# A change to a kernel

A Trainium2 kernel in raw Bass. Each change is traced through the code before it is run; then its result is given, and at the end why.

## The inputs

The reference program's inputs, by name, type and shape:

~~~text
x: float32 [6250, 128]
src: int32 [100000]
dst: int32 [100000]
edge_attr_16: float32 [100000, 16]
edge_type_8: int32 [100000]
edge_weight1: float32 [100000, 1]
L0_gnn_W_l: float32 [128, 128]
L0_gnn_b_l: float32 [128]
L0_gnn_W_r: float32 [128, 128]
L1_gnn_weight: float32 [8, 128, 128]
L1_gnn_bias: float32 [128]
L2_gnn_W: float32 [5, 256, 256]
L2_gnn_w_ih: float32 [768, 256]
L2_gnn_w_hh: float32 [768, 256]
L2_gnn_b_ih: float32 [768]
L2_gnn_b_hh: float32 [768]
L2_gnn_l0_w: float32 [256, 384]
L2_gnn_l0_b: float32 [256]
L2_gnn_l1_w: float32 [128, 256]
L2_gnn_l1_b: float32 [128]
L3_gnn_eW1: float32 [272, 128]
L3_gnn_eb1: float32 [128]
L3_gnn_eW2: float32 [128, 128]
L3_gnn_eb2: float32 [128]
L3_gnn_nW1: float32 [256, 128]
L3_gnn_nb1: float32 [128]
L3_gnn_nW2: float32 [128, 128]
L3_gnn_nb2: float32 [128]
~~~

## The kernel

This version passes the check below. Parts that the changes do not touch are left out, as marked.

~~~python
from contextlib import ExitStack
import concourse.bass as bass
from concourse import mybir
F32 = mybir.dt.float32
I32 = mybir.dt.int32
ALU = mybir.AluOpType
ACT = mybir.ActivationFunctionType
AX = mybir.AxisListType
D = 128
LANES = 125
TILES = 50
NODES = LANES * TILES
PAIRS = TILES // 2
PAIR = 2 * LANES
EDGE_COLS = 800
# ... lines 16 to 26 stand in the diff
REC2 = 2 + ATTR
STATE = 2 * D
GATES = 3 * STATE
LN_EPS = 1e-5
NORM_EPS = 1e-12
class Steps:
    def __init__(self, eng, sem, start=0):
        self.eng, self.sem, self.done = eng, sem, start
    def __call__(self, ins):
        ins.then_inc(self.sem, 1)
        self.done = self.done + 1
        self.eng.wait_ge(self.sem, self.done)
def semaphores(nc, c):
    made = []
    def clear():
        nc.clear_and_free_semaphores(made)
        nc.all_engine_barrier()
    def sem(name):
        made.append(nc.alloc_semaphore(name))
        return made[-1]
    c.callback(clear)
    return sem
def tables(nc, c):
    def dram(name, shape, dt=F32):
        return nc.dram_tensor(f"{name}_table", shape, dt, kind="Internal").ap()
    return dict(
# ... lines 53 to 57 left out
        rel=dram("rel", (NODES * RELS, D)),
        state=dram("state", (NODES, STATE)),
        xcol=dram("xcol", (NODES, D)),
    )
def constants(nc, K):
    with ExitStack() as c:
        sem = semaphores(nc, c)
# ... lines 65 to 67 left out
        block = c.enter_context(nc.Block())
# ... lines 69 to 81 left out
        def _(dve):
            dve.wait_ge(made, 2)
            dve.tensor_copy(K["iota_row"][:], iota_i[:]).then_inc(cast, 1)
            dve.tensor_copy(K["chunk_no"][:], chunk_i[:]).then_inc(cast, 1)
def sort_edges(nc, K, T, scattered, src, dst, edge_attr, edge_type, edge_weight):
    with ExitStack() as c:
        def sb(name, shape, dt=F32):
            return c.enter_context(nc.sbuf_tensor(name, shape, dt))
        sem = semaphores(nc, c)
# ... lines 91 to 124 left out
        issued, passed = sem("issued"), sem("passed")
        block = c.enter_context(nc.Block())
# ... lines 127 to 198 left out
        def _(pe):
            for k in range(2):
                pe.wait_ge(hist_done, k + 1)
                pe.matmul(count_ps[0:L, 0, 0:TILES], K["before"][0:L, 0:L], hist[:], start=True, stop=True)
                pe.matmul(count_ps[:, 1, 0:TILES], K["ones"][0:L, :], hist[:], start=True, stop=True)\
                    .then_inc(counted, 1)
# ... lines 205 to 227 left out
                    step(dve.tensor_scalar(tmp[:], bucket[:], K["iota_row"][0:L, bass.ds(t, 1)], 0.0,
                                           ALU.is_equal, ALU.add, accum_out=hist[:, bass.ds(t, 1)]))
# ... lines 230 to 235 left out
                step(dve.tensor_tensor_scan(chunks_end[:], K["ones"][:, 0:TILES], chunks[:], 0.0, ALU.mult, ALU.add))
# ... lines 237 to 248 left out
                    step(dve.tensor_scalar(tmp[:], bucket[:], K["iota_row"][0:L, bass.ds(t, 1)], None, ALU.is_equal))
# ... lines 250 to 263 left out
def load_slots(nc, K, T):
    with ExitStack() as c:
        loaded = semaphores(nc, c)("slots_loaded")
        block = c.enter_context(nc.Block())
        @block.sync
        def _(sp):
            sp.dma_start(K["rec"][:, 0:CHUNKS, :].rearrange("p q w -> p (q w)"),
                         T["slots1"].rearrange("(p q) w -> p (q w)", p=128)).then_inc(loaded, 16)
            for k in (1, 2):
                sp.dma_start(K[f"tile{k}"][:], T[f"tile_of_chunk{k}"][0:CHUNKS]
                             .rearrange("(a q) -> a q", a=1)).then_inc(loaded, 16)
            sp.wait_ge(loaded, 48)
class GatherSems:
    def __init__(self, make, row_in, name):
        self.name = name
        def sem(n):
            return make(f"{name}_{n}")
        self.idx_staged = sem("idx_staged")
        self.issued = sem("issued")
        self.row_in = row_in
        self.onehot = sem("onehot")
        self.masked = sem("masked")
        self.summed = sem("summed")
        self.psum_free = sem("psum_free")
        self.zeroed = sem("zeroed")
        self.started = sem("started")
def gather_sum(nc, K, S, rnd, table, word, width, by_row=False, weighted=False, count=False):
    NPS = 4
    onehot, rows, idx = K["onehot"], K["rows"], K["idx"]
    agg, rec = K["agg"], K["rec"]
    halves = width // D
    agg_t = agg[:, 0:halves * NODES].rearrange("p (s n) -> p s n", s=halves)
# ... lines 296 to 332 stand in the diff
                        pe.matmul(p[0:LANES, 2 * LANES:2 * LANES + 1], oh, K["ones"][:, 0:1], start=True, stop=True)
                    if by_row:
                        pe.matmul(p[0:LANES, 0:D], oh, rows[:, r, 0:D], start=True, stop=True)\
                            .then_inc(S.summed, 1)
                    else:
                        for s in range(halves):
                            last = pe.matmul(p[:, s * LANES:(s + 1) * LANES], rows[:, r, s * D:(s + 1) * D], oh,
                                             start=True, stop=True)
                        last.then_inc(S.summed, 1)
        @block.vector
        def _(dve):
            def build(chunk, h, n):
                lanes = rec[:, bass.ds(chunk, HALF), 1:2].to_broadcast([128, HALF, LANES])
                oh = onehot[:, h, :, :]
                ins = dve.tensor_tensor(oh, K["iota_row"][:, None, 0:LANES].to_broadcast([128, HALF, LANES]),
                                        lanes, ALU.is_equal)
                if weighted:
                    ins.then_inc(S.masked, 1)
                    dve.wait_ge(S.masked, n)
                    ins = dve.tensor_tensor(oh, oh, rec[:, bass.ds(chunk, HALF), 3:4]
                                            .to_broadcast([128, HALF, LANES]), ALU.mult)
                ins.then_inc(S.onehot, 1)
            dve.memset(agg[:], 0.0).then_inc(S.zeroed, 1)
            if count:
# ... lines 357 to 373 stand in the diff
                                              p[0:LANES, 2 * LANES:2 * LANES + 1], ALU.add)
                        if by_row:
                            a = agg[0:LANES, bass.ds(tile * D, D)]
                            dve.tensor_tensor(a, a, p[0:LANES, 0:D], ALU.add).then_inc(S.psum_free, 1)
                        else:
                            a = agg_t[:, :, bass.ds(tile * LANES, LANES)]
                            dve.tensor_tensor(a, a, p[:, 0:halves * LANES]
                                              .rearrange("p (s n) -> p s n", s=halves), ALU.add)\
                                .then_inc(S.psum_free, 1)
# ... lines 383 to 386 left out
ROWS_A, ROWS_B = 0, TILES * D
# ... lines 388 to 406 left out
def deviation(act, K, g, norm):
    act.wait_ge(norm.var_ok, g + 1)
    act.activation(norm.std[:], norm.mean_var[:, :, 1], ACT.Sqrt, bias=K["eps"][0:LANES, :]).then_inc(norm.std_ok, 1)
LN_STEPS = 3
def phase(nc, name):
    c = ExitStack()
    def sb(n, shape, dt=F32):
        return c.enter_context(nc.sbuf_tensor(f"{name}_{n}", shape, dt))
    make = semaphores(nc, c)
    def sem(n):
        return make(f"{name}_{n}")
    def bank(n):
        return c.enter_context(nc.psum_tensor(f"{name}_{n}", [128, 512], F32))
    return c, sb, sem, bank
def layer0_nodes(nc, K, T, x, w_l, b_l, w_r, rel_weight):
    c, sb, sem, bank = phase(nc, "l0")
# ... lines 423 to 434 left out
        loaded, step_s, ss_ok, norm_ok = sem("loaded"), sem("step"), sem("ss_ok"), sem("norm_ok")
# ... lines 436 to 442 left out
        block = c.enter_context(nc.Block())
# ... lines 444 to 571 left out
def layer1_nodes(nc, K, T, bias):
    c, sb, sem, bank = phase(nc, "l1")
    with c:
# ... lines 575 to 578 left out
        loaded, step_s = sem("loaded"), sem("step")
        x2_ok, x2_kept = sem("x2_ok"), sem("x2_kept")
        tr_ok, tr_free = sem("tr_ok"), sem("tr_free")
        block = c.enter_context(nc.Block())
        sums = rows_of(K["agg"], ROWS_A)
        rows = rows_of(K["state"], ROWS_B)
        @block.sync
        def _(sp):
            sp.dma_start(bias_all[:], bias.rearrange("(a f) -> a f", a=1).to_broadcast([LANES, D]))\
                .then_inc(loaded, 16)
        @block.gpsimd
        def _(pool):
            pool.sem_inc(x2_kept, 1)
            with pool.Fori(0, PAIRS) as g:
                pool.wait_ge(x2_ok, g + 1)
                pool.tensor_copy(rows[:, bass.ds(g * 2, 2), :], x2[:]).then_inc(x2_kept, 1)
        @block.tensor
        def _(pe):
            pe.sem_inc(tr_ok, 1)
            with pe.Fori(0, PAIRS) as g:
                pe.wait_ge(x2_ok, g + 1)
                pe.wait_ge(tr_free, g + 1)
                for j in range(2):
                    last = pe.transpose(tr[:, j * LANES:(j + 1) * LANES], x2[:, j, :], K["ident"][0:LANES, 0:LANES])
                last.then_inc(tr_ok, 1)
        @block.scalar
        def _(act):
            act.sem_inc(tr_free, 1)
            with act.Fori(0, PAIRS) as g:
                deviation(act, K, g, norm)
                act.wait_ge(tr_ok, g + 2)
                act.copy(K["state"][:, bass.ds(g * PAIR, PAIR)], tr[:, 0:PAIR]).then_inc(tr_free, 1)
# ... lines 611 to 625 left out
def first_state(nc, K, T):
    c, sb, sem, bank = phase(nc, "fs")
    with c:
        stored, cleared = sem("stored"), sem("cleared")
        zeros = sb("zeros", [LANES, 10 * D])
        block = c.enter_context(nc.Block())
        rows = rows_of(K["state"], ROWS_B)
        @block.sync
        def _(sp):
            state = T["state"].rearrange("(p t) w -> p t w", p=LANES)
            sp.dma_start(T["x2"].rearrange("(p t) f -> p t f", p=LANES), rows).then_inc(stored, 16)
            sp.dma_start(state[:, :, 0:D], rows).then_inc(stored, 16)
            sp.wait_ge(cleared, 1)
            for q in range(5):
                sp.dma_start(state[:, q * 10:(q + 1) * 10, D:STATE], zeros[:].rearrange("p (t f) -> p t f", t=10))\
                    .then_inc(stored, 16)
            sp.wait_ge(stored, 16 * 7)
        @block.vector
        def _(dve):
            dve.memset(zeros[:], 0.0).then_inc(cleared, 1)
            dve.wait_ge(stored, 16 * 7)
            dve.memset(K["state"][:, NODES:2 * NODES], 0.0).then_inc(cleared, 1)
def gated_weights(nc, K, w_ih, w_hh, b_ih, b_hh, l0_w, l1_w):
    c, sb, sem, bank = phase(nc, "gw")
    with c:
# ... lines 651 to 661 left out
        loaded, tr_ok, tr_used = sem("loaded"), sem("tr_ok"), sem("tr_used")
        block = c.enter_context(nc.Block())
        @block.sync
        def _(sp):
            for (name, w, t), r in zip(plan, raw):
                sp.dma_start(r[:], w.rearrange("(q p) k -> p q k", p=128)).then_inc(loaded, 16)
            with nc.allow_non_contiguous_dma(reason="a few biases by partition"):
                for b, r in zip((b_ih, b_hh), b_raw):
                    sp.dma_start(r[:], b.rearrange("(q p) -> p q", p=128)).then_inc(loaded, 16)
        @block.tensor
        def _(pe):
            pe.wait_ge(loaded, 16 * 6)
            for n, (src, _) in enumerate(jobs):
                if n >= 2:
                    pe.wait_ge(tr_used, n - 1)
                pe.transpose(tr[n % 2][:, 0:128], src, K["ident"][:]).then_inc(tr_ok, 1)
        @block.scalar
        def _(act):
            for n, (_, dst) in enumerate(jobs):
                act.wait_ge(tr_ok, n + 1)
                act.copy(dst, tr[n % 2][:, 0:128]).then_inc(tr_used, 1)
        @block.vector
        def _(dve):
            dve.wait_ge(loaded, 16 * 6)
            dve.tensor_tensor(K["b_rz"][:], b_raw[0][:, 0:4], b_raw[1][:, 0:4], ALU.add)
            dve.tensor_copy(K["b_n"][:, 0, :], b_raw[0][:, 4:6])
            dve.tensor_copy(K["b_n"][:, 1, :], b_raw[1][:, 4:6])
class WeightSems:
    def __init__(self, make):
        def sem(n):
            return make(f"cw_{n}")
        self.loaded, self.tr_ok, self.wt_ok, self.prod_ok = sem("loaded"), sem("tr_ok"), sem("wt_ok"), sem("prod_ok")
def combined_weight(nc, K, S, rnd, w):
    c, sb, sem, bank = phase(nc, "cw")
# ... lines 696 to 700 left out
        block = c.enter_context(nc.Block())
        N3 = GATES // 2
        @block.sync
        def _(sp):
            sp.dma_start(raw[:], w[bass.ds(rnd, 1), :, :].rearrange("a (s p) m -> p (a s) m", p=128))\
                .then_inc(S.loaded, 16)
# ... lines 707 to 722 left out
        def _(act):
            act.wait_ge(S.tr_ok, rnd + 1)
            act.copy(wt[:].rearrange("p m s -> p (m s)"), tr[:]).then_inc(S.wt_ok, 1)
            act.wait_ge(S.prod_ok, rnd + 1)
            for s in range(2):
                act.copy(K["w_comb"][:, s, 0:N3], prod[2 * s][:, 0:N3])
        @block.vector
        def _(dve):
            dve.wait_ge(S.prod_ok, rnd + 1)
            for s in range(2):
                dve.tensor_copy(K["w_comb"][:, s, N3:GATES], prod[2 * s + 1][:, 0:N3])
class GateSems:
    def __init__(self, make):
        def sem(n):
            return make(f"gru_{n}")
        self.r_ps, self.z_ps, self.n_ps, self.h_ps = sem("r_ps"), sem("z_ps"), sem("n_ps"), sem("h_ps")
        self.r_ok, self.z_ok = sem("r_ok"), sem("z_ok")
        self.t_ok, self.u_ok, self.n_ok = sem("t_ok"), sem("u_ok"), sem("n_ok")
        self.step, self.new_ok = sem("step"), sem("new_ok")
        self.kept, self.tr_ok, self.row_ok = sem("kept"), sem("tr_ok"), sem("row_ok")
        self.row_free, self.stored = sem("row_free"), sem("stored")
def gated_update(nc, K, T, S, rnd):
    c, sb, sem, bank = phase(nc, "gru")
    with c:
# ... lines 747 to 749 left out
        block = c.enter_context(nc.Block())
# ... lines 751 to 757 left out
        def _(pe):
# ... lines 759 to 781 left out
            def rows(g):
# ... lines 783 to 796 left out
        def _(act):
# ... lines 798 to 807 left out
            def rows(g):
# ... lines 809 to 819 left out
        def _(dve):
            step = Steps(dve, S.step)
            with dve.Fori(0, PAIRS) as g:
# ... lines 823 to 839 left out
                dve.wait_ge(S.tr_ok, credit + g + 1)
# ... lines 841 to 843 left out
        def _(pool):
            pool.sem_inc(S.kept, 1)
            with pool.Fori(0, PAIRS) as g:
                pool.wait_ge(S.new_ok, base + g + 1)
                pool.tensor_copy(state[:, :, bass.ds(g * PAIR, PAIR)], new[:]).then_inc(S.kept, 1)
        @block.sync
        def _(sp):
            table = T["state"].rearrange("(p t) w -> p t w", p=LANES)
            sp.sem_inc(S.row_free, 1)
            with sp.Fori(0, PAIRS) as g:
                sp.wait_ge(S.row_ok, credit + g + 2)
# ... lines 855 to 865 stand in the diff
        colrow = sb("colrow", [LANES, 2, D])
        norm = Norm(sb, sem)
        xt_ps, hid_ps, y_ps, x3t_ps, proj_ps = (bank(n) for n in ("xt_ps", "hid_ps", "y_ps", "x3t_ps", "proj_ps"))
        loaded, staged, step_s = sem("loaded"), sem("staged"), sem("step")
        xt_ps_ok, xt_ok, hid_ps_ok, hid_ok, y_ps_ok, y_used = (
            sem("xt_ps_ok"), sem("xt_ok"), sem("hid_ps_ok"), sem("hid_ok"), sem("y_ps_ok"), sem("y_used"))
        x3_ok, x3_kept, x3t_ps_ok, x3t_ok = sem("x3_ok"), sem("x3_kept"), sem("x3t_ps_ok"), sem("x3t_ok")
        proj_ps_ok, proj_ok, col_free, stored = sem("proj_ps_ok"), sem("proj_ok"), sem("col_free"), sem("stored")
# ... lines 874 to 880 stand in the diff
            with nc.allow_non_contiguous_dma(reason="a few biases by partition"):
                sp.dma_start(b0[:], l0_b.rearrange("(q p) -> p q", p=128)).then_inc(loaded, 16)
# ... lines 883 to 888 stand in the diff
                sp.dma_start(T["xcol"].rearrange("(p t) f -> p t f", p=LANES)[:, bass.ds(g * 2, 2), :], colrow[:])\
                    .then_inc(stored, 16)
                sp.wait_ge(stored, g * 16 + 16)
                sp.sem_inc(col_free, 1)
        @block.gpsimd
        def _(pool):
            def stage(g):
                pool.tensor_copy(xs[:], rows[:, bass.ds(g * 2, 2), :]).then_inc(staged, 1)
            pool.wait_ge(loaded, LOADED)
            pool.sem_inc(x3_kept, 1)
            stage(0)
            with pool.Fori(0, PAIRS - 1) as g:
# ... lines 901 to 903 left out
                pool.tensor_copy(rows[:, bass.ds(g * 2, 2), :], x3[:]).then_inc(x3_kept, 1)
            pool.wait_ge(x3_ok, PAIRS)
            pool.tensor_copy(rows[:, TILES - 2:TILES, :], x3[:]).then_inc(x3_kept, 1)
        @block.tensor
        def _(pe):
            def front(g):
# ... lines 910 to 915 left out
                pe.wait_ge(hid_ok, g + 1)
# ... lines 917 to 921 left out
                last.then_inc(hid_ps_ok, 1)
            def middle(g):
                pe.wait_ge(hid_ok, g + 2)
# ... lines 925 to 930 left out
            def back(g):
                pe.wait_ge(x3_ok, g + 1)
                for j in range(2):
                    last = pe.transpose(x3t_ps[:, j * LANES:(j + 1) * LANES], x3[:, j, :],
                                        K["ident"][0:LANES, 0:LANES])
                last.then_inc(x3t_ps_ok, 1)
# ... lines 937 to 944 stand in the diff
            front(0)
            middle(0)
            with pe.Fori(0, PAIRS - 1) as g:
                front(g + 1)
# ... lines 949 to 952 left out
        def _(act):
            def front(g):
                act.wait_ge(xt_ps_ok, g + 1)
                act.copy(xt[:], xt_ps[:, 0:PAIR]).then_inc(xt_ok, 1)
                act.wait_ge(hid_ps_ok, g + 1)
                for s in range(2):
                    last = act.activation(hid[:, s, :], hid_ps[:, s * PAIR:(s + 1) * PAIR], ACT.Relu,
                                          bias=b0[:, s:s + 1])
                last.then_inc(hid_ok, 1)
            def back(g):
                act.wait_ge(x3t_ps_ok, g + 2)
                act.copy(x3t[:], x3t_ps[:, 0:PAIR]).then_inc(x3t_ok, 1)
# ... lines 965 to 968 left out
                act.copy(colrow[:], proj[:, :, 1, :]).then_inc(proj_ok, 1)
            act.wait_ge(loaded, LOADED)
            act.sem_inc(hid_ok, 1)
# ... lines 972 to 981 left out
        def _(dve):
            step = Steps(dve, step_s)
            dve.wait_ge(loaded, LOADED)
            dve.sem_inc(y_used, 1)
            with dve.Fori(0, PAIRS) as g:
                step.done = g * (2 + LN_STEPS)
                dve.wait_ge(y_ps_ok, g + 1)
                step(dve.tensor_tensor(y[:], y_ps[0:LANES, 0:2 * D].rearrange("p (j f) -> p j f", j=2),
                                       b1[:, None, :].to_broadcast([LANES, 2, D]), ALU.add))
                dve.sem_inc(y_used, 1)
                step(dve.scalar_tensor_tensor(y[:], y[:], 0.0, rows[:, bass.ds(g * 2, 2), :], ALU.max, ALU.add))
                dve.wait_ge(x3_kept, g + 1)
# ... lines 994 to 1054 stand in the diff
                for q in range(DEEP):
# ... lines 1056 to 1174 stand in the diff
    with c:
        w1, w2 = sb("w1", [D, 2, D]), sb("w2", [D, D])
        b1, b2 = sb("b1", [D, 1]), sb("b2", [LANES, D])
        xs, xt, hid = sb("xs", [LANES, 2, D]), sb("xt", [D, PAIR]), sb("hid", [D, PAIR])
        y = sb("y", [LANES, 2, D])
# ... lines 1180 to 1184 left out
        xt_ps, hid_ps, y_ps = bank("xt_ps"), bank("hid_ps"), bank("y_ps")
        loaded, staged, step_s = sem("loaded"), sem("staged"), sem("step")
        xt_ps_ok, xt_ok, hid_ps_ok, hid_ok, y_ps_ok, y_used = (
            sem("xt_ps_ok"), sem("xt_ok"), sem("hid_ps_ok"), sem("hid_ok"), sem("y_ps_ok"), sem("y_used"))
        var_ok, std_ok, part_ok, stored, passed = (sem("var_ok"), sem("std_ok"), sem("part_ok"), sem("stored"),
                                                   sem("passed"))
        block = c.enter_context(nc.Block())
        rows = rows_of(K["agg"], ROWS_A)
        sums = K["state"]
        @block.sync
        def _(sp):
            for k in range(2):
                sp.dma_start(w1[:, k, :], n_w1[k * D:(k + 1) * D, :]).then_inc(loaded, 16)
            sp.dma_start(w2[:], n_w2).then_inc(loaded, 16)
            sp.dma_start(b1[:], n_b1.rearrange("(p a) -> p a", a=1)).then_inc(loaded, 16)
            sp.dma_start(b2[:], n_b2.rearrange("(a f) -> a f", a=1).to_broadcast([LANES, D])).then_inc(loaded, 16)
            for q in range(PARTS):
                t = slice(q * TILES // PARTS, (q + 1) * TILES // PARTS)
                sp.wait_ge(part_ok, q + 1)
                sp.dma_start(out.rearrange("(p t) f -> p t f", p=LANES)[:, t, :], rows[:, t, :]).then_inc(stored, 16)
            sp.wait_ge(stored, 16 * PARTS)
        @block.gpsimd
        def _(pool):
            pool.sem_inc(y_kept, 1)
            pool.tensor_copy(xs[:], rows[:, 0:2, :]).then_inc(staged, 1)
            with pool.Fori(0, PAIRS - 1) as g:
                pool.wait_ge(hid_ps_ok, g + 1)
# ... lines 1212 to 1286 left out
def gnn(nc, x, src, dst, edge_attr_16, edge_type_8, edge_weight1, L0_gnn_W_l, L0_gnn_b_l, L0_gnn_W_r,
# ... lines 1288 to 1290 left out
    with ExitStack() as c:
        K = {}
# ... lines 1293 to 1295 left out
        T = tables(nc, c)
        buffers(("ident", [128, 128]), ("iota_row", [128, 128]), ("ones", [128, 128]), ("before", [128, 128]),
                ("chunk_no", [128, TILE_COLS]), ("eps", [128, 1]), ("rec", [128, PAD_CHUNKS, REC1]),
                ("tile1", [1, CHUNKS], I32), ("tile2", [1, CHUNKS], I32))
        constants(nc, K)
        def sems(name, n):
            return [c.enter_context(nc.semaphore(f"{name}{r}")) for r in range(n)]
        sort_edges(nc, K, T, [sems("scattered1_", RING), sems("scattered2_", RING)], src, dst, edge_attr_16, edge_type_8, edge_weight1)
        load_slots(nc, K, T)
        buffers(("agg", [128, 2 * TILES * D]), ("state", [128, 2 * TILES * D]))
        with ExitStack() as g:
# ... lines 1307 to 1332 stand in the diff
        "L2_gnn_l0_w", "L2_gnn_l0_b", "L2_gnn_l1_w", "L2_gnn_l1_b", "L3_gnn_eW1", "L3_gnn_eb1", "L3_gnn_eW2",
        "L3_gnn_eb2", "L3_gnn_nW1", "L3_gnn_nb1", "L3_gnn_nW2", "L3_gnn_nb2"]
_OUTS = [((NODES, D), "float32")]
def kernel(**inputs):
# ... lines 1337 to 1353 left out
~~~

## The check

Each version is built for the chip and then run in the instruction-level simulator with its race detector on. The run must end, and the outputs must be finite and agree with the reference within bounds. A version can fail by a data race, a semaphore race, a deadlock, NaN or inf, wrong values, a read of memory that it has not written, or a refusal by the build. The simulator fills memory that was never written with NaN and refuses most reads of bytes that still belong to an earlier tile.

## Change 1, to the kernel above

~~~diff
--- before.py
+++ after.py
@@ -16,11 +16,14 @@
 RELS = 8
 ATTR = 16
 HALF = 4
-RING = 2 * HALF
+RING = 8
+G_HALVES = 4
+G_RING = G_HALVES * HALF
 SLOT = 128
-CHUNKS = -(-((LANES * EDGE_COLS + TILES * (SLOT - 1)) // SLOT) // RING) * RING
-TURNS = CHUNKS // RING
-DEEP = 4
+CHUNKS = -(-((LANES * EDGE_COLS + TILES * (SLOT - 1)) // SLOT) // (8 * HALF)) * 8 * HALF
+TURNS = CHUNKS // G_RING
+DEEP = 8
+FETCH = 4
 PAD_CHUNKS = CHUNKS + HALF
 TILE_COLS = 7
 REC1 = 4
@@ -296,37 +299,36 @@
     with ExitStack() as c:
         prod = [c.enter_context(nc.psum_tensor(f"{S.name}_prod{b}", [128, 512], F32)) for b in range(NPS)]
         block = c.enter_context(nc.Block())
-        s_base = rnd * (CHUNKS + RING)
+        s_base = rnd * (CHUNKS + G_RING)
         f_base = rnd * (CHUNKS + NPS)
-        z_base = rnd * 1
         @block.scalar
         def _(act):
-            act.wait_ge(S.summed, s_base + RING)
+            act.wait_ge(S.summed, s_base + G_RING)
             act.sem_inc(S.started, 1)
             with act.Fori(0, TURNS) as i:
-                for h in range(2):
-                    act.wait_ge(S.summed, s_base + i * RING + (h * HALF + HALF))
+                for h in range(G_HALVES):
+                    act.wait_ge(S.summed, s_base + i * G_RING + (h * HALF + HALF))
                     act.copy(idx[:, h * HALF:h * HALF + HALF],
-                             rec[:, bass.ds(i * RING + h * HALF, HALF), word]).then_inc(S.idx_staged, 1)
+                             rec[:, bass.ds(i * G_RING + h * HALF, HALF), word]).then_inc(S.idx_staged, 1)
         @block.gpsimd
         def _(pool):
             with pool.Fori(0, TURNS) as i:
-                for r in range(RING):
+                for r in range(G_RING):
                     if r % HALF == 0:
-                        pool.wait_ge(S.idx_staged, rnd * (TURNS * 2) + i * 2 + (r // HALF + 1))
+                        pool.wait_ge(S.idx_staged, (rnd * TURNS + i) * G_HALVES + (r // HALF + 1))
                         pool.sem_inc(S.issued, 1)
                     pool.indirect_dma_start(
                         out=rows[:, r, 0:width], out_offset=None, in_=table,
-                        in_offset=bass.IndirectOffsetOnAxis(ap=idx[:, r:r + 1], axis=0)).then_inc(S.row_in[r], 16)
+                        in_offset=bass.IndirectOffsetOnAxis(ap=idx[:, r:r + 1], axis=0)).then_inc(S.row_in[r // HALF], 16)
         @block.tensor
         def _(pe):
-            pe.sem_inc(S.summed, RING)
+            pe.sem_inc(S.summed, G_RING)
             with pe.Fori(0, TURNS) as i:
-                for r in range(RING):
+                for r in range(G_RING):
                     if r % HALF == 0:
-                        pe.wait_ge(S.onehot, rnd * (TURNS * 2 + 1) + i * 2 + (r // HALF + 1))
-                    pe.wait_ge(S.row_in[r], (rnd * TURNS + i) * 16 + 16)
-                    pe.wait_ge(S.psum_free, f_base + i * RING + (r + 1))
+                        pe.wait_ge(S.onehot, rnd * (TURNS * G_HALVES + 1) + i * G_HALVES + (r // HALF + 1))
+                        pe.wait_ge(S.row_in[r // HALF], (rnd * TURNS + i) * (16 * HALF) + 16 * HALF)
+                    pe.wait_ge(S.psum_free, f_base + i * G_RING + (r + 1))
                     p = prod[r % NPS]
                     oh = onehot[:, r // HALF, r % HALF, :]
                     if count:
@@ -357,17 +359,17 @@
                 dve.memset(K["cnt"][:], 0.0).then_inc(S.zeroed, 1)
             dve.sem_inc(S.psum_free, NPS)
             build(0, 0, 1)
-            dve.wait_ge(S.zeroed, z_base + (2 if count else 1))
+            dve.wait_ge(S.zeroed, rnd + (2 if count else 1))
             dve.sem_inc(S.started, 1)
             with dve.Fori(0, TURNS) as i:
-                for h in range(2):
-                    dve.wait_ge(S.summed, s_base + i * RING + (h * HALF + RING))
-                    build(i * RING + (h * HALF + HALF), 1 - h, i * 2 + (h + 2))
+                for h in range(G_HALVES):
+                    dve.wait_ge(S.summed, s_base + i * G_RING + ((h + 1) * HALF))
+                    build(i * G_RING + (h * HALF + HALF), (h + 1) % G_HALVES, i * G_HALVES + (h + 2))
                     for r in range(h * HALF, h * HALF + HALF):
-                        tile = dve.value_load(K["tile1"][0:1, bass.ds(i * RING + r, 1)],
+                        tile = dve.value_load(K["tile1"][0:1, bass.ds(i * G_RING + r, 1)],
                                               min_val=0, max_val=TILES - 1)
-                        dve.wait_ge(S.summed, s_base + i * RING + (r + RING + 1))
-                        dve.wait_ge(S.psum_free, f_base + i * RING + (r + NPS))
+                        dve.wait_ge(S.summed, s_base + i * G_RING + (r + G_RING + 1))
+                        dve.wait_ge(S.psum_free, f_base + i * G_RING + (r + NPS))
                         p = prod[r % NPS]
                         if count:
                             dve.tensor_tensor(K["cnt"][:, bass.ds(tile, 1)], K["cnt"][:, bass.ds(tile, 1)],
@@ -855,11 +857,12 @@
                 sp.dma_start(table[:, bass.ds(g * 2, 2), :], row[:]).then_inc(S.stored, 16)
                 sp.wait_ge(S.stored, (base + g) * 16 + 16)
                 sp.sem_inc(S.row_free, 1)
-def layer2_nodes(nc, K, T, l0_b, l1_b, e_w1):
+def layer2_nodes(nc, K, T, l0_b, l1_b, e_w1, e_b1):
     c, sb, sem, bank = phase(nc, "l2")
     with c:
         b0, b1 = sb("b0", [128, 2]), sb("b1", [LANES, D])
         w_edge = sb("w_edge", [D, 2, D])
+        b_edge = sb("b_edge", [1, D])
         xs, xt = sb("xs", [LANES, 2, D]), sb("xt", [D, PAIR])
         hid = sb("hid", [D, 2, PAIR])
         y, x3, x3t = sb("y", [LANES, 2, D]), sb("x3", [LANES, 2, D]), sb("x3t", [D, PAIR])
@@ -874,7 +877,7 @@
         block = c.enter_context(nc.Block())
         rows, source_rows = rows_of(K["agg"], ROWS_A), rows_of(K["agg"], ROWS_B)
         state = transposed(K["state"], 2)
-        LOADED = 16 * 5
+        LOADED = 16 * 6
         @block.sync
         def _(sp):
             sp.dma_start(rows, T["x2"].rearrange("(p t) f -> p t f", p=LANES)).then_inc(loaded, 16)
@@ -883,6 +886,7 @@
             sp.dma_start(b1[:], l1_b.rearrange("(a f) -> a f", a=1).to_broadcast([LANES, D])).then_inc(loaded, 16)
             for k in range(2):
                 sp.dma_start(w_edge[:, k, :], e_w1[k * D:(k + 1) * D, :]).then_inc(loaded, 16)
+            sp.dma_start(b_edge[:], e_b1.rearrange("(a f) -> a f", a=1)).then_inc(loaded, 16)
             sp.sem_inc(col_free, 1)
             with sp.Fori(0, PAIRS) as g:
                 sp.wait_ge(proj_ok, g + 2)
@@ -937,8 +941,11 @@
                 pe.wait_ge(x3t_ok, g + 1)
                 pe.wait_ge(proj_ok, g + 1)
                 for j in range(2):
-                    last = pe.matmul(proj_ps[0:LANES, j * 2 * D:(j + 1) * 2 * D], x3t[:, j * LANES:(j + 1) * LANES],
-                                     w_edge[:].rearrange("p k f -> p (k f)"), start=True, stop=True)
+                    v = x3t[:, j * LANES:(j + 1) * LANES]
+                    at_source, at_dest = (proj_ps[0:LANES, (2 * j + k) * D:(2 * j + k + 1) * D] for k in range(2))
+                    pe.matmul(at_source, v, w_edge[:, 0, :], start=True, stop=False)
+                    pe.matmul(at_source, K["ones"][0:1, 0:LANES], b_edge[:], start=False, stop=True)
+                    last = pe.matmul(at_dest, v, w_edge[:, 1, :], start=True, stop=True)
                 last.then_inc(proj_ps_ok, 1)
             pe.wait_ge(loaded, LOADED)
             pe.sem_inc(x3t_ps_ok, 1)
@@ -994,61 +1001,68 @@
                 dve.wait_ge(x3t_ps_ok, g + 1)
                 layer_norm(dve, step, g, x3, y, norm)
                 dve.sem_inc(x3_ok, 1)
-def edge_mlp(nc, K, T, row_in, e_w1, e_b1, e_w2, e_b2):
+def edge_mlp(nc, K, T, row_in, e_w1, e_w2, e_b2):
     c, sb, sem, bank = phase(nc, "l3")
     with c:
         HALVES = CHUNKS // HALF
-        W = HALF * SLOT
-        w_attr, w2, b1, b2 = sb("w_attr", [ATTR, D]), sb("w2", [D, D]), sb("b1", [D, 1]), sb("b2", [128, D])
+        W = HALF * D
+        LEAD = 3
+        w_attr = sb("w_attr", [HALF * REC2, W])
+        w2, b2 = sb("w2", [D, D]), sb("b2", [128, D])
         slots = sb("slots", [128, DEEP, HALF, REC2])
-        idx = sb("idx", [128, DEEP * HALF], I32)
-        gathered = sb("gathered", [128, DEEP * HALF, D])
+        idx = sb("idx", [128, FETCH * HALF], I32)
+        gathered = sb("gathered", [128, FETCH, W])
         onehot = sb("onehot", [128, DEEP, HALF, LANES])
-        source = sb("source", [LANES, 2, HALF, D])
-        onehot_t, attr_t = sb("onehot_t", [LANES, 2, W]), sb("attr_t", [ATTR, 2, W])
-        hid, pre, msg = sb("hid", [D, 2, W]), sb("pre", [128, W]), sb("msg", [128, 2, W])
-        onehot_ps, attr_ps, hid_ps, msg_ps, sum_ps = (bank(n) for n in ("onehot_ps", "attr_ps", "hid_ps", "msg_ps",
-                                                                        "sum_ps"))
+        onehot_t, slots_t = sb("onehot_t", [LANES, 2, HALF * SLOT]), sb("slots_t", [HALF * REC2, 2, SLOT])
+        pre1, hid, hid_t = sb("pre1", [128, W]), sb("hid", [128, 2, W]), sb("hid_t", [D, 2, HALF * SLOT])
+        pre2, msg = sb("pre2", [128, W]), sb("msg", [128, 2, W])
+        onehot_ps, slots_ps, hid_ps, hid_t_ps, msg_ps, sum_ps = (
+            bank(n) for n in ("onehot_ps", "slots_ps", "hid_ps", "hid_t_ps", "msg_ps", "sum_ps"))
         loaded, zeroed = sem("loaded"), sem("zeroed")
         slots_in = [sem(f"slots_in{q}") for q in range(DEEP)]
-        idx_ok, issued = sem("idx_ok"), sem("issued")
-        onehot_ok, source_ok = sem("onehot_ok"), sem("source_ok")
-        tr_ok, tr_used = sem("tr_ok"), sem("tr_used")
-        hid_ps_ok, hid_ok, msg_ps_ok, pre_ok, msg_ok = (sem("hid_ps_ok"), sem("hid_ok"), sem("msg_ps_ok"),
-                                                        sem("pre_ok"), sem("msg_ok"))
+        idx_ok, issued, onehot_ok = sem("idx_ok"), sem("issued"), sem("onehot_ok")
+        tr_ps_ok, tr_ok = sem("tr_ps_ok"), sem("tr_ok")
+        hid_ps_ok, pre1_ok, hid_ok = sem("hid_ps_ok"), sem("pre1_ok"), sem("hid_ok")
+        hid_t_ps_ok, hid_t_ok = sem("hid_t_ps_ok"), sem("hid_t_ok")
+        msg_ps_ok, pre2_ok, msg_ok = sem("msg_ps_ok"), sem("pre2_ok"), sem("msg_ok")
         sum_ok, added = sem("sum_ok"), sem("added")
         block = c.enter_context(nc.Block())
         source_rows = rows_of(K["agg"], ROWS_B)
         sums = K["state"]
         def number(i, off):
             return off if i is None else i * DEEP + off
-        def turn(i, off):
-            return off // DEEP if i is None else i + off // DEEP
         def run(eng, step):
-            for j in range(-2, DEEP):
+            for j in range(-LEAD, DEEP):
                 step(None, j)
             with eng.Fori(0, HALVES // DEEP - 2) as i:
                 for q in range(DEEP):
                     step(i, DEEP + q)
-            for j in range(HALVES - DEEP, HALVES + 2):
+            for j in range(HALVES - DEEP, HALVES + LEAD):
                 step(None, j)
         def exists(i, off):
             return i is not None or 0 <= off < HALVES
         def wait_half(eng, s, i, off):
             if i is not None or off >= 0:
                 eng.wait_ge(s, number(i, off) + 1)
+        def wait_slots(eng, i, off):
+            turn = off // DEEP if i is None else i + off // DEEP
+            eng.wait_ge(slots_in[off % DEEP], turn * 16 + 16)
+        def tile_of(eng, i, off, k):
+            return eng.value_load(K["tile2"][0:1, bass.ds(number(i, off) * HALF + k, 1)],
+                                  min_val=0, max_val=TILES - 1)
         @block.sync
         def _(sp):
-            sp.dma_start(w_attr[:], e_w1[2 * D:2 * D + ATTR, :]).then_inc(loaded, 16)
+            sp.wait_ge(zeroed, 2)
+            for k in range(HALF):
+                sp.dma_start(w_attr[k * REC2 + 2:(k + 1) * REC2, k * D:(k + 1) * D], e_w1[2 * D:2 * D + ATTR, :])\
+                    .then_inc(loaded, 16)
             sp.dma_start(w2[:], e_w2).then_inc(loaded, 16)
-            sp.dma_start(b1[:], e_b1.rearrange("(p a) -> p a", a=1)).then_inc(loaded, 16)
             sp.dma_start(b2[:], e_b2.rearrange("(a f) -> a f", a=1).to_broadcast([128, D])).then_inc(loaded, 16)
             table = T["slots2"].rearrange("(p q) w -> p q w", p=128)
             def load(i, off):
-                if exists(i, off):
-                    wait_half(sp, hid_ps_ok, i, off - DEEP)
-                    sp.dma_start(slots[:, off % DEEP], table[:, bass.ds(number(i, off) * HALF, HALF), :])\
-                        .then_inc(slots_in[off % DEEP], 16)
+                wait_half(sp, tr_ps_ok, i, off - DEEP)
+                sp.dma_start(slots[:, off % DEEP], table[:, bass.ds(number(i, off) * HALF, HALF), :])\
+                    .then_inc(slots_in[off % DEEP], 16)
             for j in range(DEEP):
                 load(None, j)
             with sp.Fori(0, HALVES // DEEP - 1) as i:
@@ -1056,119 +1070,123 @@
                     load(i, DEEP + q)
         @block.gpsimd
         def _(pool):
-            with pool.Fori(0, HALVES // DEEP) as i:
-                for q in range(DEEP):
-                    pool.wait_ge(idx_ok, i * DEEP + (q + 1))
+            with pool.Fori(0, HALVES // FETCH) as i:
+                for q in range(FETCH):
+                    pool.wait_ge(idx_ok, i * FETCH + (q + 1))
                     pool.sem_inc(issued, 1)
-                    for r in range(q * HALF, (q + 1) * HALF):
+                    for k in range(HALF):
+                        r = q * HALF + k
                         pool.indirect_dma_start(
-                            out=gathered[:, r, :], out_offset=None, in_=T["xcol"],
-                            in_offset=bass.IndirectOffsetOnAxis(ap=idx[:, r:r + 1], axis=0)).then_inc(row_in[r], 16)
-        @block.scalar
-        def _(act):
-            def step(i, off):
-                if exists(i, off + 1):
-                    wait_half(act, tr_ok, i, off + 1)
-                    b = (off + 1) % 2
-                    act.copy(onehot_t[:, b, :], onehot_ps[0:LANES, :])
-                    act.copy(attr_t[:, b, :], attr_ps[0:ATTR, :]).then_inc(tr_used, 1)
-                if exists(i, off):
-                    wait_half(act, hid_ps_ok, i, off)
-                    act.activation(hid[:, off % 2, :], hid_ps[:], ACT.Silu, bias=b1[:]).then_inc(hid_ok, 1)
-                if exists(i, off - 1):
-                    wait_half(act, pre_ok, i, off - 1)
-                    act.activation(msg[:, (off - 1) % 2, :], pre[:], ACT.Silu).then_inc(msg_ok, 1)
-                if exists(i, off + 3):
-                    q = (off + 3) % DEEP
-                    act.wait_ge(slots_in[q], turn(i, off + 3) * 16 + 16)
-                    act.copy(idx[:, q * HALF:(q + 1) * HALF], slots[:, q, :, 0]).then_inc(idx_ok, 1)
-            act.wait_ge(loaded, 64)
-            act.wait_ge(slots_in[0], 16)
-            act.copy(idx[:, 0:HALF], slots[:, 0, :, 0]).then_inc(idx_ok, 1)
-            run(act, step)
+                            out=gathered[:, q, k * D:(k + 1) * D], out_offset=None, in_=T["xcol"],
+                            in_offset=bass.IndirectOffsetOnAxis(ap=idx[:, r:r + 1], axis=0)).then_inc(row_in[q], 16)
         @block.tensor
         def _(pe):
             def step(i, off):
                 if exists(i, off + 1):
                     q = (off + 1) % DEEP
                     wait_half(pe, onehot_ok, i, off + 1)
-                    wait_half(pe, tr_used, i, off)
+                    wait_half(pe, tr_ok, i, off)
                     for k in range(HALF):
                         pe.transpose(onehot_ps[0:LANES, k * SLOT:(k + 1) * SLOT], onehot[:, q, k, :], K["ident"][:])
-                    for k in range(HALF):
-                        last = pe.transpose(attr_ps[0:ATTR, k * SLOT:(k + 1) * SLOT], slots[:, q, k, 2:REC2],
-                                            K["ident"][:])
-                    last.then_inc(tr_ok, 1)
+                    pe.transpose(slots_ps[0:HALF * REC2, 0:SLOT], slots[:, q].rearrange("p k w -> p (k w)"), K["ident"][:])\
+                        .then_inc(tr_ps_ok, 1)
                 if exists(i, off):
-                    q = off % DEEP
-                    wait_half(pe, tr_used, i, off)
-                    wait_half(pe, source_ok, i, off)
-                    wait_half(pe, hid_ok, i, off - 1)
-                    for k in range(HALF):
-                        pe.wait_ge(row_in[q * HALF + k], turn(i, off) * 16 + 16)
-                        out = hid_ps[:, k * SLOT:(k + 1) * SLOT]
-                        pe.matmul(out, source[:, off % 2, k, :], onehot_t[:, off % 2, k * SLOT:(k + 1) * SLOT],
-                                  start=True, stop=False)
-                        pe.matmul(out, gathered[:, q * HALF + k, :], K["ident"][:], start=False, stop=False)
-                        last = pe.matmul(out, w_attr[:], attr_t[:, off % 2, k * SLOT:(k + 1) * SLOT],
-                                         start=False, stop=True)
+                    tiles = [tile_of(pe, i, off, k) for k in range(HALF)]
+                    wait_half(pe, tr_ok, i, off)
+                    wait_half(pe, pre1_ok, i, off - 1)
+                    pe.matmul(hid_ps[:], slots_t[:, off % 2, :], w_attr[:], start=True, stop=False)
+                    for k, tile in enumerate(tiles):
+                        last = pe.matmul(hid_ps[:, k * D:(k + 1) * D],
+                                         onehot_t[:, off % 2, k * SLOT:(k + 1) * SLOT],
+                                         source_rows[:, bass.ds(tile, 1), :].rearrange("p a f -> p (a f)"),
+                                         start=False, stop=(k == HALF - 1))
                     last.then_inc(hid_ps_ok, 1)
                 if exists(i, off - 1):
                     wait_half(pe, hid_ok, i, off - 1)
-                    wait_half(pe, pre_ok, i, off - 2)
+                    wait_half(pe, hid_t_ok, i, off - 2)
+                    for k in range(HALF):
+                        last = pe.transpose(hid_t_ps[:, k * SLOT:(k + 1) * SLOT],
+                                            hid[:, (off - 1) % 2, k * D:(k + 1) * D], K["ident"][:])
+                    last.then_inc(hid_t_ps_ok, 1)
+                if exists(i, off - 2):
+                    wait_half(pe, hid_t_ok, i, off - 2)
+                    wait_half(pe, pre2_ok, i, off - 3)
                     for k in range(HALF):
                         last = pe.matmul(msg_ps[:, k * D:(k + 1) * D],
-                                         hid[:, (off - 1) % 2, k * SLOT:(k + 1) * SLOT], w2[:], start=True, stop=True)
+                                         hid_t[:, off % 2, k * SLOT:(k + 1) * SLOT], w2[:], start=True, stop=True)
                     last.then_inc(msg_ps_ok, 1)
-                if exists(i, off - 2):
-                    wait_half(pe, msg_ok, i, off - 2)
-                    if i is not None or off - 3 >= 0:
-                        pe.wait_ge(added, number(i, off - 2) * HALF)
+                if exists(i, off - 3):
+                    wait_half(pe, msg_ok, i, off - 3)
+                    if i is not None or off - 4 >= 0:
+                        pe.wait_ge(added, number(i, off - 3) * HALF)
                     for k in range(HALF):
                         last = pe.matmul(sum_ps[:, k * LANES:(k + 1) * LANES],
-                                         msg[:, (off - 2) % 2, k * D:(k + 1) * D], onehot[:, (off - 2) % DEEP, k, :],
+                                         msg[:, (off - 3) % 2, k * D:(k + 1) * D], onehot[:, (off - 3) % DEEP, k, :],
                                          start=True, stop=True)
                     last.then_inc(sum_ok, 1)
-            pe.wait_ge(loaded, 64)
+            pe.wait_ge(loaded, 96)
             run(pe, step)
+        @block.scalar
+        def _(act):
+            def step(i, off):
+                if exists(i, off + 1):
+                    b = (off + 1) % 2
+                    wait_half(act, tr_ps_ok, i, off + 1)
+                    wait_half(act, hid_ps_ok, i, off - 1)
+                    act.copy(onehot_t[:, b, :], onehot_ps[0:LANES, :])
+                    act.copy(slots_t[:, b, :], slots_ps[0:HALF * REC2, 0:SLOT]).then_inc(tr_ok, 1)
+                if exists(i, off - 1):
+                    wait_half(act, hid_t_ps_ok, i, off - 1)
+                    wait_half(act, msg_ps_ok, i, off - 3)
+                    act.copy(hid_t[:, (off - 1) % 2, :], hid_t_ps[:]).then_inc(hid_t_ok, 1)
+                if exists(i, off):
+                    wait_half(act, pre1_ok, i, off)
+                    wait_half(act, hid_t_ps_ok, i, off - 2)
+                    act.activation(hid[:, off % 2, :], pre1[:], ACT.Silu).then_inc(hid_ok, 1)
+                if exists(i, off + 3):
+                    q = (off + 3) % FETCH
+                    wait_slots(act, i, off + 3)
+                    wait_half(act, pre1_ok, i, off - 1)
+                    act.copy(idx[:, q * HALF:(q + 1) * HALF], slots[:, (off + 3) % DEEP, :, 0]).then_inc(idx_ok, 1)
+                if exists(i, off - 2):
+                    wait_half(act, pre2_ok, i, off - 2)
+                    wait_half(act, sum_ok, i, off - 4)
+                    act.activation(msg[:, off % 2, :], pre2[:], ACT.Silu).then_inc(msg_ok, 1)
+            run(act, step)
         @block.vector
         def _(dve):
-            def tile_of(i, off, k):
-                return dve.value_load(K["tile2"][0:1, bass.ds(number(i, off) * HALF + k, 1)],
-                                      min_val=0, max_val=TILES - 1)
-            def build(i, off):
-                q = off % DEEP
-                dve.wait_ge(slots_in[q], turn(i, off) * 16 + 16)
-                dve.tensor_tensor(onehot[:, q], K["iota_row"][:, None, 0:LANES].to_broadcast([128, HALF, LANES]),
-                                  slots[:, q, :, 1:2].to_broadcast([128, HALF, LANES]), ALU.is_equal)\
-                    .then_inc(onehot_ok, 1)
             def step(i, off):
-                if exists(i, off + 1):
-                    tiles = [tile_of(i, off + 1, k) for k in range(HALF)]
-                    wait_half(dve, hid_ps_ok, i, off - 1)
+                if exists(i, off - 3):
+                    tiles = [tile_of(dve, i, off - 3, k) for k in range(HALF)]
+                    wait_half(dve, sum_ok, i, off - 3)
                     for k, tile in enumerate(tiles):
-                        last = dve.tensor_copy(source[:, (off + 1) % 2, k, :],
-                                               source_rows[:, bass.ds(tile, 1), :].rearrange("p a f -> p (a f)"))
-                    last.then_inc(source_ok, 1)
-                if exists(i, off - 1):
-                    wait_half(dve, msg_ps_ok, i, off - 1)
-                    wait_half(dve, msg_ok, i, off - 2)
-                    dve.tensor_tensor(pre[:].rearrange("p (k f) -> p k f", k=HALF),
-                                      msg_ps[:].rearrange("p (k f) -> p k f", k=HALF),
-                                      b2[:, None, :].to_broadcast([128, HALF, D]), ALU.add).then_inc(pre_ok, 1)
-                if exists(i, off - 2):
-                    tiles = [tile_of(i, off - 2, k) for k in range(HALF)]
-                    wait_half(dve, sum_ok, i, off - 2)
-                    for k, tile in enumerate(tiles):
-                        if i is not None or (off - 2) * HALF + k > 0:
-                            dve.wait_ge(added, number(i, off - 2) * HALF + k)
+                        if i is not None or (off - 3) * HALF + k > 0:
+                            dve.wait_ge(added, number(i, off - 3) * HALF + k)
                         a = sums[:, bass.ds(tile * LANES, LANES)]
                         dve.tensor_tensor(a, a, sum_ps[:, k * LANES:(k + 1) * LANES], ALU.add).then_inc(added, 1)
                 if exists(i, off + 2):
-                    build(i, off + 2)
+                    q = (off + 2) % DEEP
+                    wait_slots(dve, i, off + 2)
+                    wait_half(dve, sum_ok, i, off + 2 - DEEP)
+                    dve.tensor_tensor(onehot[:, q], K["iota_row"][:, None, 0:LANES].to_broadcast([128, HALF, LANES]),
+                                      slots[:, q, :, 1:2].to_broadcast([128, HALF, LANES]), ALU.is_equal)\
+                        .then_inc(onehot_ok, 1)
+                if exists(i, off):
+                    wait_half(dve, hid_ps_ok, i, off)
+                    turn = off // FETCH if i is None else i * (DEEP // FETCH) + off // FETCH
+                    dve.wait_ge(row_in[off % FETCH], turn * (16 * HALF) + 16 * HALF)
+                    wait_half(dve, hid_ok, i, off - 1)
+                    dve.tensor_tensor(pre1[:], hid_ps[:], gathered[:, off % FETCH, :], ALU.add).then_inc(pre1_ok, 1)
+                if exists(i, off - 2):
+                    wait_half(dve, msg_ps_ok, i, off - 2)
+                    wait_half(dve, msg_ok, i, off - 3)
+                    dve.tensor_tensor(pre2[:].rearrange("p (k f) -> p k f", k=HALF),
+                                      msg_ps[:].rearrange("p (k f) -> p k f", k=HALF),
+                                      b2[:, None, :].to_broadcast([128, HALF, D]), ALU.add).then_inc(pre2_ok, 1)
+            dve.memset(w_attr[:], 0.0).then_inc(zeroed, 1)
             dve.memset(sums[:, 0:NODES], 0.0).then_inc(zeroed, 1)
-            dve.wait_ge(loaded, 64)
-            dve.wait_ge(zeroed, 1)
+            dve.wait_ge(zeroed, 2)
+            dve.wait_ge(loaded, 96)
             run(dve, step)
 def layer3_nodes(nc, K, T, n_w1, n_b1, n_w2, n_b2, out):
     c, sb, sem, bank = phase(nc, "l4")
@@ -1307,26 +1325,27 @@
             def scoped(*specs):
                 for name, shape, *dt in specs:
                     K[name] = g.enter_context(nc.sbuf_tensor(name, shape, *(dt or [F32])))
-            scoped(("onehot", [128, 2, HALF, LANES]), ("rows", [128, RING, STATE]), ("idx", [128, RING], I32))
+            scoped(("onehot", [128, G_HALVES, HALF, LANES]), ("rows", [128, G_RING, STATE]),
+                   ("idx", [128, G_RING], I32))
             with ExitStack() as q:
                 K["cnt"] = q.enter_context(nc.sbuf_tensor("cnt", [LANES, TILES], F32))
-                gather_sum(nc, K, GatherSems(semaphores(nc, q), sems("g0_row_in", RING), "g0"), 0, x, 0, D, count=True)
+                gather_sum(nc, K, GatherSems(semaphores(nc, q), sems("g0_row_in", G_HALVES), "g0"), 0, x, 0, D, count=True)
                 layer0_nodes(nc, K, T, x, L0_gnn_W_l, L0_gnn_b_l, L0_gnn_W_r, L1_gnn_weight)
             with ExitStack() as q:
-                gather_sum(nc, K, GatherSems(semaphores(nc, q), sems("g1_row_in", RING), "g1"), 0, T["rel"], 2, D, by_row=True, weighted=True)
+                gather_sum(nc, K, GatherSems(semaphores(nc, q), sems("g1_row_in", G_HALVES), "g1"), 0, T["rel"], 2, D, by_row=True, weighted=True)
                 layer1_nodes(nc, K, T, L1_gnn_bias)
                 first_state(nc, K, T)
             scoped(("w_ih_t", [128, 2, GATES]), ("w_hh_t", [128, 2, GATES]), ("w_comb", [128, 2, GATES]),
                    ("l0_t", [128, 3, 256]), ("l1_t", [128, 2, D]), ("b_rz", [128, 4]), ("b_n", [128, 2, 2]))
             gated_weights(nc, K, L2_gnn_w_ih, L2_gnn_w_hh, L2_gnn_b_ih, L2_gnn_b_hh, L2_gnn_l0_w, L2_gnn_l1_w)
             with ExitStack() as q:
-                gather_s, weight_s, gate_s = GatherSems(semaphores(nc, q), sems("g2_row_in", RING), "g2"), WeightSems(semaphores(nc, q)), GateSems(semaphores(nc, q))
+                gather_s, weight_s, gate_s = GatherSems(semaphores(nc, q), sems("g2_row_in", G_HALVES), "g2"), WeightSems(semaphores(nc, q)), GateSems(semaphores(nc, q))
                 with nc.Fori(0, L2_gnn_W.shape[0]) as rnd:
                     combined_weight(nc, K, weight_s, rnd, L2_gnn_W)
                     gather_sum(nc, K, gather_s, rnd, T["state"], 0, STATE)
                     gated_update(nc, K, T, gate_s, rnd)
-            layer2_nodes(nc, K, T, L2_gnn_l0_b, L2_gnn_l1_b, L3_gnn_eW1)
-        edge_mlp(nc, K, T, sems("edge_row_in", DEEP * HALF), L3_gnn_eW1, L3_gnn_eb1, L3_gnn_eW2, L3_gnn_eb2)
+            layer2_nodes(nc, K, T, L2_gnn_l0_b, L2_gnn_l1_b, L3_gnn_eW1, L3_gnn_eb1)
+        edge_mlp(nc, K, T, sems("edge_row_in", FETCH), L3_gnn_eW1, L3_gnn_eW2, L3_gnn_eb2)
         layer3_nodes(nc, K, T, L3_gnn_nW1, L3_gnn_nb1, L3_gnn_nW2, L3_gnn_nb2, out)
 _INS = ["x", "src", "dst", "edge_attr_16", "edge_type_8", "edge_weight1", "L0_gnn_W_l", "L0_gnn_b_l", "L0_gnn_W_r",
         "L1_gnn_weight", "L1_gnn_bias", "L2_gnn_W", "L2_gnn_w_ih", "L2_gnn_w_hh", "L2_gnn_b_ih", "L2_gnn_b_hh",
~~~

### Trace

1. Hunks in order.
 - Constants: `G_HALVES=4`, `G_RING=16`, `DEEP=8`, `FETCH=4`, new `CHUNKS` rounding, `TURNS`.
 - `gather_sum`: 16-slot ring over `idx`, `rows`, `onehot`; four `row_in` semaphores instead of eight; new targets on `summed`, `onehot`, `psum_free`, `idx_staged`.
 - `layer2_nodes`: `b_edge`, `LOADED`, a bias matmul in `proj_ps`.
 - `edge_mlp`: slot-major hidden layer, block-diagonal `w_attr`, six banks, `LEAD=3`, a new set of semaphores, slots ring of 8, fetch ring of 4, `value_load` on PE.
 - `gnn`: shapes, semaphore counts, arguments.

2. Constants. (100000+6350)//128 = 830, rounded up to a multiple of 32 gives 832, as rounding to 8 did. `TURNS` = 52, `HALVES` = 208. 832/16, 208/8 and 208/4 are whole. The last `build` starts at 51*16+12+4 = 832 and ends at 835, inside `PAD_CHUNKS` = 836, the same columns as before.

3. Gather `idx` and `rows`. `pe.sem_inc(S.summed, G_RING)` starts at 16. ACT turn 0 passes at 4, 8, 12, 16. Turn 1, h=0 waits 20, so matmuls 0..3 are done and their rows had landed. Turn 51, h=3 waits 832, meaning 816 matmuls, exactly the previous use of half 3. Round 1 has `s_base` = 848 = 16+832, consistent.

4. Shared `row_in[r // HALF]`: can a later DMA fill the count? Four DMAs give 64, and PE waits the full multiple of 64. The next four are issued only after `idx_staged`, which follows the matmuls that followed that wait. Only the full sum is used, which is what the Trainium skill's DMA page asks.

5. Gather `onehot`. At h=3, i=0, `build` writes half 0 after a wait for 16, which zero matmuls already satisfy. Is half 0 still being read? DVE has earlier waited `s_base + i * G_RING + (r + G_RING + 1)` with r=11, that is 28, so twelve matmuls are done. At h=0, i=1 it writes half 1 after having waited 32. PE's target i*4+h+1 matches build number i*4+h+2 for the following half. The suspicion fails on that r=11 wait.

6. Gather PSUM: 16 is a multiple of `NPS` = 4. PE waits `f_base+i*16+r+1` against 4 plus adds, so bank r%4 has been drained. `masked` n = i*4+h+2 counts each build. `zeroed` keeps its value with `rnd` written in.

7. Layer 2. Six DMAs give 96 = `LOADED`. In `proj_ps`, `at_source` starts, then the K=1 bias matmul adds where the bits were just set; `at_dest` starts later and clears bits only when the previous group is complete. `b_edge` is [1,128], `K["ones"][0:1, 0:LANES]` gives M=125. The shapes are legal.

8. Space. The permanent buffers come to about 124.5 KB, the gather scope 24.4 KB, the weights 22.6 KB, leaving about 41 KB. `edge_mlp` adds about 51 KB after the scope closes. No tight total.

9. Edge arithmetic. `slots` flattened is 72 columns; the transpose gives [72,128]. `w_attr` rows k*18+2 to k*18+17 hold weights; others are zero from the memset, and SP waits `zeroed` 2 before its DMAs. The whole-bank matmul with start=True sets the bits, and four onehot matmuls accumulate by columns. Four plus two DMAs give 96, awaited by PE and DVE.

10. `run`: -3..7, then 24 trips covering 8..199, then 200..210. Half 207 reaches off-3 at 210. `load` covers 0..7 and then 8..207.

11. Rings in a middle trip, off = n. `idx` for n+3 waits `pre1_ok` of n-1, whose DVE step waited `row_in`. `hid` waits `hid_t_ps_ok` n-2, `hid_t` half n-1 waits `msg_ps_ok` n-3, `msg` half n-2 waits `sum_ok` n-4, `onehot` n+2 waits `sum_ok` n-6, `onehot_t` n+1 waits `hid_ps_ok` n-1. Each is the previous user of that slot. Banks: `hid_ps` after `pre1_ok` n-1, `msg_ps` half n-2 after `pre2_ok` n-3, `sum_ps` after `added`. All match.

12. Deadlock? ACT step n needs PE step n's transposes, which need DVE step n-1 and ACT step n-1. DVE step n needs `sum_ok` n-3 from PE step n, needing `msg_ok` n-3 from ACT step n-1. `hid_ps_ok` n needs `pre1_ok` n-1. No cycle appears.

13. `slots` reuse. The old wait was `hid_ps_ok` n-4, behind ACT's `tr_used`. The new one is `wait_half(sp, tr_ps_ok, i, off - DEEP)`. Readers of half n: DVE's onehot build (PE waits `onehot_ok`), PE's transpose (increments `tr_ps_ok`), and ACT's `act.copy(idx..., slots[:, (off + 3) % DEEP, :, 0])`. Is ACT's read before `tr_ps_ok` n+1? For n>=1, PE at step n-1 waits `tr_ok` of half n-1, incremented in ACT step n-2, after the idx copy of step n-3 in ACT's FIFO queue. That orders halves 1 and up.

14. Half 0. PE transposes it at step -1, where `wait_half(pe, tr_ok, i, off)` has off = -1 and emits nothing. PE has waited only `loaded` 96 and `onehot_ok` 1. DVE's build of half 0 at step -2 waited `slots_in[0]` 16, `zeroed` and `loaded`; its `sum_ok` wait is off 2-8-2 < 0, absent. SP's own waits were `zeroed` 2. ACT appears in none of them.

15. So on trip i=0, q=0 SP sees `tr_ps_ok` >= 1 and starts half 8 into `slots[:, 0]`, while ACT at step -3 reads `slots[:, 0, :, 0]` with only `slots_in[0]` >= 16 before it. Does another path carry ACT's read to SP? `idx_ok` leads to Pool, `row_in` and DVE step 0, later than DVE's half-0 build. Loads 1..7 have no waits. Nothing closes this pair; a delayed ACT would fetch indices of half 8.

16. The same gap leaves half 8's increments of `slots_in[0]` unordered with ACT's wait for 16, a secondary semaphore complaint. They cannot produce a premature 16, since `tr_ps_ok` 1 already implies 16.

17. Weighing. Gather and layer 2 hold. In likely timing ACT reads half 0 long before the reload, so values would be right, but the ordering is missing on every schedule and a happens-before detector should report ACT's read of `slots` against the half-8 DMA. The forecast is a data race, with the semaphore form of the same gap as the alternative.

Verdict before the run: it fails with a data race (chance of passing: 19 in 100).

### Result

The version failed with a data race.

~~~text
RaceCondition: Single-core race (core 0)
WRITE(l3_slots) without proper synchronization with prior op READ(l3_slots) which is Activation instruction #4604, but this WRITE is only synchronized with Activation instructions through #4603. The current op is SDMA packets on HWDGE queue of SP (qSPDynamicHW) engines 0,1,2,3,4,5,6,7,8,9,10,11,12,13,14,15 (#245 on engine 0).
Prior Instruction I-7300 : ACT TensorCopy wait:S[l3_slots_in0]>=16 out=[dt.int32@l3_idx_set:[[16, 128], [1, 4]]] in=[dt.float32@l3_slots_set:[[576, 128], [18, 4]]]  update:S[l3_idx_ok]++1
Current Instruction I-4506 :  SP DMACopy out=[dt.float32@l3_slots_set:[[576, 128], [1, 72]], R64[SP_bcreg0_lo:SP_bcreg0_hi]] in=[dt.float32@slots2_table_set:R[SP_tmp_4504][[14976, 128], [1, 72]], R64[SP_bcreg0_lo:SP_bcreg0_hi]] queue=qSPDynamicHW mode=Copy oob_is_err=True cce_op=AluOpType.bypass single_packet=False ant_dge_precooked=True  update:S[l3_slots_in0]+=16
~~~

## Trying a fix

Steps 14 and 15 found it: READ #4604 (I-7300) is ACT's half-0 index copy; the WRITE, SP's I-4506, is ordered only through ACT #4603. The reload needs an ACT signal after that copy; `tr_ok`, which itself follows `tr_ps_ok`, supplies it for every half.

~~~diff
--- before.py
+++ after.py
@@ -1061,5 +1061,5 @@
             table = T["slots2"].rearrange("(p q) w -> p q w", p=128)
             def load(i, off):
-                wait_half(sp, tr_ps_ok, i, off - DEEP)
+                wait_half(sp, tr_ok, i, off - DEEP)
                 sp.dma_start(slots[:, off % DEEP], table[:, bass.ds(number(i, off) * HALF, HALF), :])\
                     .then_inc(slots_in[off % DEEP], 16)
~~~

ACT increments `tr_ok` for half n at step n-1, two steps after its index copy of that half, and after waiting for `tr_ps_ok`, so the PE and DVE readers stay covered. The same edge orders the new `slots_in` increments after ACT's wait. The later signal delays the load of half n+8, which ACT needs only at step n+5, so no cycle appears. The remaining risk is a second fault in the rest of `edge_mlp`, which the early stop hid. Chance of passing: 86 in 100.

The patched version passed the check.

The run confirms that `tr_ok` closes the reported pair and that nothing hidden behind it fails the check; the patched version was not run on a chip. The patch cures the fault by ordering, and orders more than the reported pair needs: each reload from half 8 on now also waits for ACT's copies into `onehot_t` and `slots_t`, which do not read `slots`. By the code, a wait for `idx_ok` of the same half, kept beside the one for `tr_ps_ok`, would order the pair as well.

## Why change 1 failed

The rule that decides the case is the Trainium skill's architecture page: engines run in parallel and are ordered only through semaphores. In the passing kernel SP waited for `hid_ps_ok`, which PE reached only behind ACT's `tr_used` for the same half, after the index copy. On a chip the gap is the same: a late ACT would take half 8's indices. This was not run on a chip.

The trace in hindsight. The forecast was right. Step 14 decided it by evaluating the PE wait at off = -1 and finding it empty, and step 15 named the pair that the message then reported. Step 13's exemption for halves 1 and up holds. Step 16 is wrong to call its gap a semaphore complaint, and step 17 to keep it as the alternative. An increment that a `wait_ge` did not count is safe when it is ordered after the increments that the wait counted, and half 8's are: as step 16 itself says, `tr_ps_ok` 1 already implies the first 16. There was no semaphore race even before the patch. The deciding steps used no left-out line.

To carry over. When a change moves a buffer's reload onto another semaphore, list every engine that reads the slot and follow each read to that semaphore. Do this separately for the first prologue items, where a helper such as `wait_half` emits no wait for negative indices.
